# A change to a kernel

A Trainium2 kernel in Tile. Each change is traced through the code before it is run; then its result is given, and at the end why.

## The inputs

The reference program's inputs, by name, type and shape:

~~~text
L0_attn_X: float32 [4, 512, 512]
L0_attn_ln_w: float32 [512]
L0_attn_ln_b: float32 [512]
L0_attn_W_in: float32 [512, 1536]
L0_attn_W_out: float32 [512, 512]
L0_ffn_gate_w: float32 [512, 64]
L0_ffn_bias: float32 [64]
L0_ffn_w_gate: float32 [64, 512, 192]
L0_ffn_w_up: float32 [64, 512, 192]
L0_ffn_w_down: float32 [64, 192, 512]
L0_ffn_ws_gate: float32 [512, 192]
L0_ffn_ws_up: float32 [512, 192]
L0_ffn_ws_down: float32 [192, 512]
~~~

## The kernel

This version passes the check below. Parts that the changes do not touch are left out, as marked.

~~~python
import math
from contextlib import ExitStack
import concourse.bass as bass
import concourse.tile as tile
from concourse import mybir
from concourse.masks import make_identity
from concourse._compat import with_exitstack
F32 = mybir.dt.float32
BF = mybir.dt.bfloat16
U32 = mybir.dt.uint32
I32 = mybir.dt.int32
AF = mybir.ActivationFunctionType
ALU = mybir.AluOpType
AX = mybir.AxisListType
P = 128
B, S, D = 4, 512, 512
T = B * S
NT = T // P
TPB = S // P
DC = D // P
H, DH = 16, 32
HG = P // DH
NC = H // HG
ROT = DH // 2
E, K, F = 64, 6, 192
G, KG = 8, 4
EG = E // G
# ... lines 28 to 30 left out
EPS = 1e-5
SA, SB = 12, 8
XW = D + E
WS, WX = 2, 3
FC = F - P
GA = 6
# ... lines 37 to 43 stand in the diff
        if self.left:
            self.left.pop(0)[1]()
    def short(self):
        if self.left and self.left[0][0] < 1.0:
            self.take()
    def long(self, keep=0):
# ... lines 50 to 58 stand in the diff
    nc = tc.nc
    X = X.flatten_outer_dims()
    out = out.flatten_outer_dims()
    const = ctx.enter_context(tc.tile_pool(name="const", bufs=1))
    small = ctx.enter_context(tc.tile_pool(name="small", bufs=4))
    xp = ctx.enter_context(tc.tile_pool(name="xp", bufs=3))
    wp = ctx.enter_context(tc.tile_pool(name="wp", bufs=WS))
    dram = ctx.enter_context(tc.tile_pool(name="dram", bufs=1, space=bass.MemoryType.DRAM))
    gw = const.tile([P, DC, E], F32, name="gw")
    nc.scalar.dma_start(gw, gate_w.rearrange("(p c) e -> p c e", c=DC))
    bias_h = const.tile([P, E], F32, name="bias_h")
    nc.scalar.dma_start(bias_h, bias.partition_broadcast(P))
    nc.gpsimd.tensor_scalar(bias_h, bias_h, 0.5, None, ALU.add)
    wsgu = const.tile([P, 2, DC, F], F32, name="wsgu")
    wsd = const.tile([FH, 2, D], F32, name="wsd")
    lnw_b = const.tile([P, D], F32, name="lnw_b")
    lnb_b = const.tile([P, D], F32, name="lnb_b")
# ... lines 76 to 80 left out
    before = const.tile([P, P], BF, name="before")
    nc.gpsimd.affine_select(out=before, in_=ones, compare_op=ALU.is_gt, fill=0.0, base=0,
                            pattern=[[1, P]], channel_multiplier=-1)
    ones8 = const.tile([P, G, G], F32, name="ones8")
    nc.gpsimd.memset(ones8, 1.0)
    lower = const.tile([P, G, G], F32, name="lower")
    nc.gpsimd.affine_select(out=lower, in_=ones8, compare_op=ALU.is_gt, fill=0.0, base=0,
                            pattern=[[1, G], [-1, G]], channel_multiplier=0)
    digit_a = const.tile([P, SA, EG], BF, name="digit_a")
    nc.gpsimd.iota(digit_a, pattern=[[1, SA], [0, EG]], base=1, channel_multiplier=0,
                   allow_small_or_imprecise_dtypes=True)
    digit_b = const.tile([P, SB, EG], BF, name="digit_b")
    nc.gpsimd.iota(digit_b, pattern=[[1, SB], [0, EG]], base=0, channel_multiplier=0,
                   allow_small_or_imprecise_dtypes=True)
    part_1 = const.tile([P, 1], F32, name="part_1")
    nc.gpsimd.iota(part_1, pattern=[[0, 1]], base=1, channel_multiplier=1, allow_small_or_imprecise_dtypes=True)
    dump = const.tile([P, 1], F32, name="dump")
# ... lines 98 to 104 stand in the diff
                                pattern=[[-1, EG], [-EG, SA]], channel_multiplier=1)
        nc.vector.tensor_reduce(same, eyes, AX.X, ALU.max)
        band = once.tile([CAP, SA], BF, name="band")
        nc.vector.tensor_reduce(band, eyes.rearrange("p e a -> p a e"), AX.X, ALU.max)
        nc.gpsimd.memset(sel, 0.0)
        for b in range(SB):
# ... lines 111 to 141 stand in the diff
            nc.tensor.matmul(gu[:rows, :2 * F].rearrange("p (w f) -> p w f", w=2),
                             lhsT=bT[:, c, :], rhs=weights[:, :, c, :], start=c == 0, stop=c == DC - 1)
        sg = pool.tile([P, F], F32, tag="sg", name="sg")
        h = pool.tile([P, F], F32, tag="h", name="h")
        nc.scalar.activation(sg[:rows], gu[:rows, 0:F], AF.Tanh, scale=0.5)
        nc.vector.scalar_tensor_tensor(sg[:rows], sg[:rows], 1.0, gu[:rows, 0:F], ALU.add, ALU.mult)
        nc.vector.tensor_mul(h[:rows], sg[:rows], gu[:rows, F:2 * F])
        return h
    xn_d = [dram.tile([T + P, XW], F32, tag=f"xn_d{i}", name=f"xn_d{i}") for i in range(2)]
    total = [[dram.tile([T + P, D], F32, tag=f"total{i}{j}", name=f"total{i}{j}") if (i, j) != (1, 0) else out
              for j in range(2)] for i in range(2)]
    late_d = dram.tile([S, D], F32, tag="late_d", name="late_d")
    def clear(layer, tiles):
        done = [nc.sync.dma_start(total[layer][1][t * P:(t + 1) * P, :], zero[:, :D]).ins for t in tiles]
# ... lines 156 to 162 left out
    SENT = mybir.DependencyInfo(mybir.DependencyClass.Sync, mybir.DependencyReason.DATA)
# ... lines 164 to 174 left out
    def load_now(*args):
        for go in load_pair(*args):
            go()
    class Route:
        def __init__(self, layer):
            self.layer = layer
            self.before_g = const.tile([P, E], BF, tag=f"before{layer}", name="before_g")
            nc.vector.memset(self.before_g, 0.0)
            self.acc = const.tile([CAP, G, 2 * SB, EG], BF, tag="acc", name="acc")
            self.en = const.tile([CAP, E], U32, tag="en", name="en")
            self.stats, self.xn, self.xT, self.lgs, self.h, self.hT = {}, {}, {}, {}, {}, {}
            self.M, self.Ms, self.late = {}, {}, []
        def use(self, rp, psT, psM, xn_bufs, xt_bufs, span):
# ... lines 188 to 195 stand in the diff
            if g not in self.lgs:
                self.lgs[g] = self.rp.tile([P, TPB, E], F32, tag="lgs", name="lgs")
        def row(self, g, xs, i):
            t = g * TPB + i
            xn = self.rp.tile([P, D], F32, tag="xn", name="xn", bufs=self.xn_bufs)
            rs, off = self.stats.pop((g, i))
            nc.scalar.activation(xn.rearrange("p (c q) -> p q c", c=DC), xs[i].rearrange("p (q c) -> p q c", c=DC),
                                 AF.Identity, scale=rs, bias=off)
            nc.sync.dma_start(xn_d[self.layer][t * P:(t + 1) * P, 0:D], xn)
            self.xn[g, i] = xn
        def turn(self, g, i):
            xT = self.xp.tile([P, DC, P], F32, tag="xT", name="xT", bufs=self.xt_bufs)
            transposed(xT, self.xn.pop((g, i)), DC, P, P, self.psT, nc.scalar.copy)
            self.xT[g, i] = xT
        def score(self, g, i):
            lg = self.psM.tile([P, 512], F32, tag="ps", name="lg")
            for c in range(DC):
                nc.tensor.matmul(lg[:, :E], lhsT=self.xT[g, i][:, c, :], rhs=gw[:, c, :],
# ... lines 214 to 219 stand in the diff
                                           ALU.mult, ALU.add)
            gs = sb.rearrange("p t (g e) -> p (t g) e", g=G)
            m1 = rp.tile([P, TPB * G, 4], F32, tag="m1", name="m1", bufs=1)
            m2 = rp.tile([P, TPB * G, 4], F32, tag="m2", name="m2", bufs=1)
            mt = rp.tile([P, TPB * G, 2], F32, tag="mt", name="mt", bufs=1)
            nc.vector.tensor_tensor(m1, gs[:, :, 0:4], gs[:, :, 4:8], ALU.max)
            nc.vector.tensor_tensor(m2, gs[:, :, 0:4], gs[:, :, 4:8], ALU.min)
            for w in (2, 1):
                nc.vector.tensor_tensor(mt[:, :, 0:w], m1[:, :, 0:w], m1[:, :, w:2 * w], ALU.min)
# ... lines 229 to 234 stand in the diff
            own = grp.unsqueeze(3).to_broadcast([P, TPB, G, G])
            gt = rp.tile([P, TPB, G, G], F32, tag="gt", name="gt", bufs=1)
            eq = rp.tile([P, TPB, G, G], F32, tag="eq", name="eq", bufs=1)
            nc.vector.tensor_tensor(gt, other, own, ALU.is_gt)
            nc.vector.tensor_tensor(eq, other, own, ALU.is_equal)
            eqv = eq.rearrange("p t g j -> p t (g j)")
# ... lines 241 to 246 stand in the diff
            inn = rp.tile([P, TPB * G], F32, tag="inn", name="inn")
            off = rp.tile([P, TPB * G], F32, tag="off", name="off")
# ... lines 249 to 254 stand in the diff
            nc.vector.tensor_tensor(sx[:, :, :E].rearrange("p t (g e) -> p t g e", g=G),
# ... lines 256 to 261 stand in the diff
            nc.vector.memset(top[:, :, K:], BIG)
# ... lines 263 to 268 stand in the diff
            nc.vector.tensor_copy(Ms[:, 0, :], self.before_g)
            for i in range(1, TPB):
                nc.vector.tensor_add(Ms[:, i, :], Ms[:, i - 1, :], M[:, i - 1, :])
# ... lines 272 to 277 stand in the diff
            nc.vector.tensor_reduce(den, wt, AX.X, ALU.add)
            nc.vector.reciprocal(den, den)
            nc.vector.tensor_scalar(den, den, W_SCALE, None, ALU.mult)
            nc.vector.tensor_tensor(wt, wt, den.unsqueeze(2).to_broadcast([P, TPB, E]), ALU.mult)
            self.late.append((xn_d[self.layer][g * S:(g + 1) * S, D:XW].rearrange("(t p) e -> p t e", p=P), wt))
        def count(self, g):
            rp, M, Ms = self.rp, self.M.pop(g), self.Ms.pop(g)
            pp = self.psM.tile([P, 512], F32, tag="ps", name="pp")
            n = TPB * E
            nc.tensor.matmul(pp[:, :n], lhsT=before, rhs=M.rearrange("p t e -> p (t e)"), start=True, stop=False)
            nc.tensor.matmul(pp[:, :n], lhsT=ones, rhs=Ms.rearrange("p t e -> p (t e)"), start=False, stop=True)
            ppv = pp[:, :n].rearrange("p (t e) -> p t e", t=TPB)
            q = rp.tile([P, TPB, E], I32, tag="eq", name="q", bufs=1)
            nc.vector.tensor_copy(q, ppv)
            nc.vector.tensor_single_scalar(q, q, SB.bit_length() - 1, ALU.arith_shift_right)
            lo = rp.tile([P, TPB, E], BF, tag="lo", name="lo", bufs=1)
            nc.vector.scalar_tensor_tensor(lo, q, -float(SB), ppv, ALU.mult, ALU.add)
            nc.vector.scalar_tensor_tensor(M, ppv, float(CAP), M, ALU.is_lt, ALU.mult)
            hv = rp.tile([P, TPB, E], BF, tag="hv", name="hv", bufs=1)
            nc.vector.scalar_tensor_tensor(hv, q, 1.0, M, ALU.add, ALU.mult)
            self.hv, self.lo = hv, lo
        def digits(self, g, i):
            rp, n = self.rp, self.span
            hi, lo = [t[:, i:i + n, :].rearrange("p t (g e) -> p (t g) e", g=G) for t in (self.hv, self.lo)]
# ... lines 302 to 319 stand in the diff
                for q in range(h):
                    for j in range(n):
                        r = j * G + k * h + q
                        nc.tensor.matmul(ov[:, q].rearrange("p w e -> p (w e)"),
                                         lhsT=A[:, r].rearrange("p a e -> p (a e)"),
                                         rhs=V[:, r].rearrange("p w b -> p (w b)"), start=j == 0, stop=j == n - 1)
                to = self.acc[:, k * h:(k + 1) * h]
                if g + i == 0:
                    nc.vector.tensor_copy(to, ov)
                else:
                    nc.vector.tensor_tensor(to, ov, to, ALU.add)
        def finish(self):
            Z = self.rp.tile([CAP, 2, SB, G, EG], BF, tag="Z", name="Z", bufs=1)
# ... lines 333 to 351 left out
        def down(self, g, xs, i, to=None):
# ... lines 353 to 363 left out
    def experts(layer, en, extra, psA, psB, psD):
        with ExitStack() as s:
            ep = s.enter_context(tc.tile_pool(name=f"ep{layer}", bufs=2))
            rows = {}
# ... lines 368 to 374 left out
            def turn(e):
                bTs[e] = ep.tile([P, DC, CAP], F32, tag="bT", name="bT", bufs=4)
                transposed(bTs[e], rows[e], DC, P, CAP, psA, nc.vector.tensor_copy)
            def hidden(n):
                wg, wu, _ = loaded[layer, n]
# ... lines 380 to 420 left out
            turn(0)
            turn(1)
            for n in range(E // 2 + 1):
                for e in range(2 * n + GA, min(2 * n + GA + 2, E)):
                    load_rows(e)
                if n + 1 < E // 2:
                    turn(2 * n + 2)
                    turn(2 * n + 3)
                if n < E // 2:
                    hidden(n)
                if n > 0:
                    down(n - 1)
# ... lines 433 to 444 stand in the diff
            xs = []
            for t in range(NT):
                g, i = divmod(t, TPB)
                x = (rp if g == 0 else xp).tile([P, D], F32, tag=f"x{i}", name=f"x{i}", bufs=1 if g == 0 else 3)
                nc.sync.dma_start(x, X[t * P:(t + 1) * P, :])
                if i == 0:
                    xs.append([])
                xs[g].append(x)
                if t == TPB - 1:
                    nc.sync.dma_start(wsgu[:, 0], ws_gate.rearrange("(p c) f -> p c f", c=DC))
# ... lines 455 to 461 stand in the diff
                    route.row(0, xs[0], i)
                    route.turn(0, i)
                if i > 0:
                    route.score(0, i - 1)
            rest = [go for n in range(WS + WX) for go in load_pair(0, n, extra)]
            more = [lambda t=t: clear(0, (t,)) for t in range(NT + 1)]
            more += [lambda: nc.sync.dma_start(rope_sb, rope.rearrange("(i p) c -> p i c", p=P)),
                     lambda: nc.sync.dma_start(lnw_b, ln_w.partition_broadcast(P)),
                     lambda: nc.sync.dma_start(lnb_b, ln_b.partition_broadcast(P))]
            def some(n):
                for todo in (rest, more):
                    for _ in range(min(n, len(todo))):
                        todo.pop(0)()
            for g in range(B):
# ... lines 476 to 482 left out
                for i in range(TPB + 1):
                    if i > 0 and g < B - 1:
                        route.turn_h(g, i - 1)
                    if i < TPB and g < B - 1:
                        route.turn(g + 1, i)
                        route.gate(g, i)
                        route.score(g + 1, i)
                        if i + 1 < TPB:
                            route.row(g + 1, xs[g + 1], i + 1)
                    route.store()
                    some(1)
                    if i == TPB - 1:
                        route.count(g)
                    if i > 0 and g < B - 1:
# ... lines 497 to 509 stand in the diff
                if i > 0:
                    route.turn_h(B - 1, i - 1)
                    route.down(B - 1, xs[B - 1], i - 1, late_d[(i - 1) * P:i * P, :])
            route.store()
    win = []
    for n in range(4):
        if n % 2 == 0:
            slot = wp.tile([P, 4608], F32, tag="w", name="w")
        win.append(slot[:, n % 2 * DC * D:(n % 2 + 1) * DC * D].rearrange("p (c f) -> p c f", c=DC))
        src = W_out if n == 3 else W_in[:, n * D:(n + 1) * D]
        nc.sync.dma_start(win[n], src.rearrange("(c p) f -> p c f", p=P))
    with ExitStack() as s:
        qp = s.enter_context(tc.tile_pool(name="qp", bufs=2))
        ap = s.enter_context(tc.tile_pool(name="ap", bufs=2))
# ... lines 524 to 584 stand in the diff
                    nc.tensor.matmul(pq, lhsT=lTs[i][:, c, :], rhs=win[n][:, c, :],
                                     start=c == 0, stop=c == DC - 1)
                if n == 2:
                    nc.scalar.copy(v[b][:, i, :], pq)
                    return
                qk = ap.tile([P, H, DH], F32, tag="qk", name="qk")
# ... lines 591 to 596 stand in the diff
                    nc.vector.tensor_tensor(
                        rt[:, :, o:ROT:2], qk[:, :, 1 - o:ROT:2],
                        sinb[:, o:ROT:2].unsqueeze(1).to_broadcast([P, H, ROT // 2]), ALU.mult)
                nc.vector.tensor_tensor(qk[:, :, 0:ROT], qk[:, :, 0:ROT], cosb, ALU.mult)
                nc.vector.tensor_add(qk[:, :, 0:ROT], qk[:, :, 0:ROT], rt)
            def heads(i, n):
                to = (qT, kT)[n][b][:, :, i * P:(i + 1) * P]
                if n == 0:
# ... lines 605 to 615 stand in the diff
                if i + 1 < TPB:
                    pieces.append((0.5, lambda i=i: turn(i + 1)))
                pieces.append((3.4, lambda i=i: proj(i, 2)))
# ... lines 619 to 651 stand in the diff
                    pieces.append((0.3, lambda i=i: route.turn_h(b, i - 1)))
                pieces.append((4.3, lambda i=i: gated(i)))
                if i + 1 < TPB:
# ... lines 655 to 678 stand in the diff
            for c in range(NC):
                for q in range(TPB):
                    scs = [psS.tile([P, 2, S], F32, tag="sc", name="sc") for _ in range(2)]
                    for j in range(HG):
                        rows = slice(j * DH, (j + 1) * DH)
                        nc.tensor.matmul(scs[j // 2][:, j % 2, :], lhsT=qT[b][rows, c, q * P:(q + 1) * P],
                                         rhs=kT[b][rows, c, :], start=True, stop=True)
# ... lines 686 to 691 stand in the diff
                                             bias=nmq[:, q, j * DH + c:j * DH + c + 1],
                                             accum_out=sm[:, q, j, c:c + 1])
                    pieces.long(keep)
            nc.scalar.activation(sm, sm, AF.Ln)
            nc.vector.tensor_tensor(nmv[:, :, :, 0:NC], nmv[:, :, :, 0:NC], sm, ALU.subtract)
        def rows_of_sums(b):
            nmT[b] = qp.tile([P, S], F32, tag="nmT", name="nmT", bufs=1)
            ps = psT.tile([P, 512], F32, tag="ps", name="ps_m")
            for q in range(TPB):
                nc.tensor.transpose(ps[:, q * P:(q + 1) * P], nmq[:, q, :], ident)
            nc.scalar.copy(nmT[b], ps)
        def context(b, pieces, room):
            cx = {}
            def scores(c, kt):
                scs = [psS.tile([P, 2, S], F32, tag="sc", name="sct") for _ in range(2)]
                for j in range(HG):
                    rows = slice(j * DH, (j + 1) * DH)
                    nc.tensor.matmul(scs[j // 2][:, j % 2, :], lhsT=kT[b][rows, c, kt * P:(kt + 1) * P],
                                     rhs=qT[b][rows, c, :], start=True, stop=False)
                for j in range(HG):
                    rows = slice(j * DH, j * DH + NC)
# ... lines 713 to 720 left out
            def values(c, kt, pTs):
# ... lines 722 to 727 left out
                for j in range(HG):
                    h = c * HG + j
                    nc.tensor.matmul(cx[c][j * DH:(j + 1) * DH, :], lhsT=v[b][:, kt, h * DH:(h + 1) * DH],
                                     rhs=pTs[j // 2][:, j % 2, :], start=kt == 0, stop=kt == TPB - 1)
                if kt == TPB - 1:
                    nc.vector.tensor_copy(qT[b][:, c, :], cx.pop(c))
            held = None
            for c in range(NC):
                for kt in range(TPB):
                    scs = scores(c, kt)
                    pieces.short()
                    pTs = exps(scs)
# ... lines 740 to 789 stand in the diff
                work.take()
                work.take()
            if b + 2 == B:
# ... lines 793 to 803 stand in the diff
            p[1]()
        load_now(1, 1, None)
    with ExitStack() as s:
        extra = s.enter_context(tc.tile_pool(name="wx1", bufs=WX))
        for n in range(WS, WS + WX):
            load_now(1, n, extra)
        psA = s.enter_context(tc.tile_pool(name="psA1", bufs=2, space=bass.MemoryType.PSUM))
        psB = s.enter_context(tc.tile_pool(name="psB1", bufs=2, space=bass.MemoryType.PSUM))
        psD = s.enter_context(tc.tile_pool(name="psD1", bufs=4, space=bass.MemoryType.PSUM))
        with ExitStack() as f:
            g = B - 1
            route.use(f.enter_context(tc.tile_pool(name="rp2", bufs=1)), psA, psD, TPB, TPB, TPB)
            for tiles in ((0, 1), (2, 3)):
                route.begin(g, xs[g], tiles)
                for i in tiles:
                    route.row(g, xs[g], i)
            for i in range(TPB + 1):
                if i < TPB:
                    route.turn(g, i)
                if i > 0:
                    route.score(g, i - 1)
            route.choose(g)
            for i in range(TPB):
                route.gate(g, i)
                route.turn_h(g, i)
                if i > 0:
# ... lines 830 to 835 stand in the diff
            route.store()
        experts(1, route.en, extra, psA, psB, psD)
        for t in range(NT):
            rows = slice(t * P, (t + 1) * P)
            nc.gpsimd.dma_start(out[rows, :], total[1][1][rows, :], accum_op=ALU.add, max_dma_last_dim=D)
# ... lines 841 to 843 left out
def _rope_table():
    import numpy as np
    f = np.float32
    inv = f(1.0) / np.power(f(10000.0), np.arange(0, ROT, 2, dtype=f) / f(ROT)).astype(f)
    ang = np.arange(S, dtype=f)[:, None] * inv[None, :]
# ... lines 849 to 851 left out
def kernel(**inputs):
# ... lines 853 to 861 left out
    for name, a in given.items():
        arrays[f"in_{name}_dram"] = a
        args.append(nc.dram_tensor(f"in_{name}_dram", a.shape, _mybir.dt.from_np(a.dtype), kind="ExternalInput").ap())
    args.append(nc.dram_tensor("out_0_dram", (B, S, D), _mybir.dt.float32, kind="ExternalOutput").ap())
# ... lines 866 to 869 left out
~~~

## The check

Each version is built for the chip and then run in the instruction-level simulator with its race detector on. The run must end, and the outputs must be finite and agree with the reference within bounds. A version can fail by a data race, a semaphore race, a deadlock, NaN or inf, wrong values, a read of memory that it has not written, or a refusal by the build. The simulator fills memory that was never written with NaN and refuses most reads of bytes that still belong to an earlier tile. Tile gives a tile its slot at its first write; tiles of one tag take their slots in the order in which the code first writes them, while other ready work may be reordered; a deadlock over slots is found when the kernel is built. The race detector takes semaphore waits and drains, with what follows from them, as order. Queue order serves between TensorE's matmuls and transposes, except in the row-tile case below; on another engine it does not order a compute instruction's write after an earlier compute instruction's read, whatever the distance. It also counts as data races, when nothing orders them, two engines on one PSUM bank and 32-partition quadrant, reads included; two matmuls from different row tiles of one tiling mode into one bank and quadrant; and two Pool instructions in which different Q7 cores both read or both write the same 16 partitions, the cores being counted from each operand's start partition. A wait on an engine's compute instruction covers its earlier compute instructions. Most reads of SBUF or PSUM bytes last written under another tensor's name are refused, padding included.

## Change 1, to the kernel above

~~~diff
--- before.py
+++ after.py
@@ -37,7 +37,7 @@
 W_SCALE = 0.25 * 2.5
 class Pieces:
     def __init__(self):
-        self.left = []
+        self.left, self.deferred, self.later = [], [], []
     def add(self, pieces):
         self.left.extend(pieces)
     def take(self):
@@ -50,9 +50,16 @@
         if sum(p[0] >= 1.0 for p in self.left) > keep:
             self.short()
             self.take()
+    def flush(self, n=0):
+        todo, self.deferred = self.deferred + self.later[:n], []
+        del self.later[:n]
+        for go in todo:
+            go()
     def all(self):
         while self.left:
             self.take()
+            self.flush()
+        self.flush(len(self.later))
 @with_exitstack
 def macaron_kernel(ctx: ExitStack, tc: tile.TileContext, X, ln_w, ln_b, W_in, W_out, gate_w, bias,
                    w_gate, w_up, w_down, ws_gate, ws_up, ws_down, rope, out):
@@ -98,7 +105,15 @@
     nc.gpsimd.iota(dump, pattern=[[0, 1]], base=T + 1, channel_multiplier=1, allow_small_or_imprecise_dtypes=True)
     same = const.tile([CAP, EG], BF, name="same")
     sel = const.tile([CAP, SB, SA, SB], BF, name="sel")
+    pick = const.tile([P, NC, P], F32, name="pick")
     with tc.tile_pool(name="once", bufs=1) as once:
+        pick1 = once.tile([P, NC, P], F32, name="pick1")
+        nc.gpsimd.memset(pick1, 1.0)
+        nc.gpsimd.memset(pick, 0.0)
+        for j in range(HG):
+            nc.gpsimd.affine_select(out=pick[j * DH:j * DH + DH], in_=pick1[j * DH:j * DH + DH],
+                                    compare_op=ALU.is_equal, fill=0.0, base=0,
+                                    pattern=[[-1, NC], [0, P]], channel_multiplier=1)
         eyes = once.tile([CAP, EG, SA], BF, name="eyes")
         nc.gpsimd.affine_select(out=eyes, in_=ones[:CAP, :EG * SA].rearrange("p (e a) -> p e a", e=EG),
                                 compare_op=ALU.is_equal, fill=0.0, base=0,
@@ -111,31 +126,38 @@
             nc.gpsimd.tensor_copy(sel[:, b, :, b], band)
     zero = const.tile([P, XW], F32, name="zero")
     nc.gpsimd.memset(zero, 0.0)
-    def norm_stats(rows, own=""):
-        n = len(rows)
-        def stat(name, *dims, dtype=F32):
-            return small.tile([P, n, *dims], dtype, tag=name + own, name=name)
-        st, mv, v, c, rs = stat("st", 6), stat("mv", 2), stat("v"), stat("c"), stat("rs")
-        half = stat("half", dtype=I32)
+    def row_stats(rows, own=""):
+        mv = small.tile([P, len(rows), 2], F32, tag="mv" + own, name="mv")
         for i, r in enumerate(rows):
-            nc.vector.bn_stats(st[:, i, :], r)
-            nc.vector.bn_aggr(mv[:, i, :], st[:, i, :])
-        nc.vector.tensor_scalar(v, mv[:, :, 1], EPS, None, ALU.add)
+            st = small.tile([P, 6], F32, tag="st", name="st")
+            nc.vector.bn_stats(st, r)
+            nc.vector.bn_aggr(mv[:, i, :], st)
+        return mv
+    def rsqrt(v, n):
+        c, rs = (small.tile([P, n], F32, tag=f"{t}{n}", name=t) for t in ("c", "rs"))
+        half = small.tile([P, n], I32, tag=f"half{n}", name="half")
         nc.vector.tensor_single_scalar(half, v.bitcast(I32), 1, ALU.arith_shift_right)
         nc.vector.tensor_scalar(rs.bitcast(I32), half, -1.0, float(0x5f3759df), ALU.mult, ALU.add)
         for _ in range(3):
             nc.vector.scalar_tensor_tensor(c, rs, -0.5, rs, ALU.mult, ALU.mult)
             nc.vector.tensor_mul(c, c, v)
             nc.vector.scalar_tensor_tensor(rs, c, 1.5, rs, ALU.add, ALU.mult)
-        return mv, rs
-    def normalize(dst, src, mv, rs, i):
-        nc.vector.tensor_scalar(dst, src, mv[:, i, 0:1], rs[:, i:i + 1], ALU.subtract, ALU.mult)
+        return rs
+    def norm_stats(mv, n):
+        v = small.tile([P, n], F32, tag=f"v{n}", name="v")
+        nc.vector.tensor_scalar(v, mv[:, :, 1], EPS, None, ALU.add)
+        return rsqrt(v, n)
+    def both_stats(mv, n):
+        v = small.tile([P, 2, n], F32, tag=f"vv{n}", name="vv")
+        nc.vector.tensor_scalar(v[:, 0], mv[:, :, 1], EPS, None, ALU.add)
+        nc.vector.tensor_scalar(v[:, 1], mv[:, :, 1], 1.0 + EPS, EPS * EPS, ALU.mult, ALU.add)
+        return rsqrt(v.rearrange("p w n -> p (w n)"), 2 * n)
     def transposed(dst, src, n, w, rows, pool, copy):
         ps = pool.tile([P, 512], F32, tag="ps", name="ps_t")
         view = ps[:w, :n * rows].rearrange("p (c r) -> p c r", c=n)
         for c in range(n):
             nc.tensor.transpose(view[:, c, :], src[:, c * w:(c + 1) * w], ident[:rows, :rows])
-        copy(dst, view)
+        return copy(dst, view)
     def gate_up(bT, weights, rows, psum, pool):
         gu = psum.tile([P, 512], F32, tag="ps", name="gu")
         for c in range(DC):
@@ -188,8 +210,11 @@
             self.rp, self.psT, self.psM, self.span = rp, psT, psM, span
             self.xn_bufs, self.xt_bufs, self.xp = xn_bufs, xt_bufs, rp
         def begin(self, g, xs, tiles=range(TPB)):
-            mv, rs = norm_stats([xs[i] for i in tiles], "r")
-            off = small.tile([P, len(tiles)], F32, tag="off", name="off")
+            self.ready(g, row_stats([xs[i] for i in tiles], "r"), tiles)
+        def ready(self, g, mv, tiles=range(TPB)):
+            n = len(tiles)
+            rs = norm_stats(mv, n)
+            off = small.tile([P, n], F32, tag="off", name="off")
             self.begun = nc.vector.scalar_tensor_tensor(off, mv[:, :, 0], -1.0, rs, ALU.mult, ALU.mult).ins
             for k, i in enumerate(tiles):
                 self.stats[g, i] = rs[:, k:k + 1], off[:, k:k + 1]
@@ -214,6 +239,9 @@
                                  start=c == 0, stop=c == DC - 1)
             nc.scalar.activation(self.lgs[g][:, i, :], lg[:, :E], AF.Tanh, scale=0.5)
         def choose(self, g):
+            for _ in self.choices(g):
+                pass
+        def choices(self, g):
             rp, tanhs = self.rp, self.lgs[g]
             sb = rp.tile([P, TPB, E], F32, tag="sb", name="sb", bufs=1)
             nc.vector.scalar_tensor_tensor(sb, tanhs, 0.5, bias_h.unsqueeze(1).to_broadcast([P, TPB, E]),
@@ -229,6 +257,7 @@
                 nc.vector.tensor_tensor(m1[:, :, 0:w], m1[:, :, 0:w], m1[:, :, w:2 * w], ALU.max)
                 nc.vector.tensor_tensor(m2[:, :, 0:w], m2[:, :, 0:w], m2[:, :, w:2 * w], ALU.max)
                 nc.vector.tensor_tensor(m2[:, :, 0:w], m2[:, :, 0:w], mt[:, :, 0:w], ALU.max)
+            yield
             grp = rp.tile([P, TPB, G], F32, tag="grp", name="grp")
             nc.vector.tensor_add(grp.rearrange("p t g -> p (t g)"), m1[:, :, 0], m2[:, :, 0])
             other = grp.unsqueeze(2).to_broadcast([P, TPB, G, G])
@@ -241,6 +270,7 @@
             nc.vector.tensor_tensor(
                 eqv, eqv, lower.rearrange("p g j -> p (g j)").unsqueeze(1).to_broadcast([P, TPB, G * G]),
                 ALU.mult)
+            yield
             nc.vector.tensor_add(gt, gt, eq)
             rank = rp.tile([P, TPB, G], F32, tag="rank", name="rank")
             nc.vector.tensor_reduce(rank, gt, AX.X, ALU.add)
@@ -249,6 +279,7 @@
             rankf = rank.rearrange("p t g -> p (t g)")
             nc.vector.tensor_scalar(inn, rankf, float(KG), None, ALU.is_lt)
             nc.vector.tensor_scalar(off, rankf, float(KG), NEG, ALU.is_ge, ALU.mult)
+            yield
             nc.vector.tensor_tensor(gs, gs, inn.unsqueeze(2).to_broadcast([P, TPB * G, EG]), ALU.mult)
             sx = rp.tile([P, TPB, E + 8 - K], F32, tag="gt", name="sx", bufs=1)
             nc.vector.memset(sx[:, :, E:], BIG)
@@ -256,6 +287,7 @@
                                     sb.rearrange("p t (g e) -> p t g e", g=G),
                                     off.rearrange("p (t g) -> p t g", t=TPB).unsqueeze(3).to_broadcast([P, TPB, G, EG]),
                                     ALU.add)
+            yield
             top = rp.tile([P, TPB, 8], F32, tag="top", name="top")
             for i in range(TPB):
                 nc.vector.max(top[:, i, :], sx[:, i, :E])
@@ -263,6 +295,7 @@
             sy = rp.tile([P, TPB, E + 8 - K], F32, tag="eq", name="sy", bufs=1)
             for i in range(TPB):
                 nc.vector.match_replace(sy[:, i, :], top[:, i, :], sx[:, i, :], 0.5 * BIG)
+            yield
             M = rp.tile([P, TPB, E], BF, tag="M", name="M", bufs=2)
             nc.vector.tensor_tensor(M, sx[:, :, :E], sy[:, :, :E], ALU.not_equal)
             Ms = rp.tile([P, TPB, E], BF, tag="Ms", name="Ms", bufs=2)
@@ -272,6 +305,7 @@
             if g < NT // TPB - 1:
                 nc.vector.tensor_add(self.before_g, Ms[:, TPB - 1, :], M[:, TPB - 1, :])
             self.M[g], self.Ms[g] = M, Ms
+            yield
             wt = rp.tile([P, TPB, E], F32, tag="sb", name="wt", bufs=1)
             nc.vector.scalar_tensor_tensor(wt, tanhs, 1.0, M, ALU.add, ALU.mult)
             den = rp.tile([P, TPB], F32, tag="den", name="den")
@@ -302,18 +336,21 @@
             A = rp.tile([P, n * G, SA, EG], BF, tag="A", name="A", bufs=1)
             nc.vector.tensor_tensor(A, hi.unsqueeze(2).to_broadcast([P, n * G, SA, EG]),
                                     digit_a.unsqueeze(1).to_broadcast([P, n * G, SA, EG]), ALU.is_equal)
-            L = rp.tile([P, n * G, SB, EG], BF, tag="L", name="L", bufs=1)
+            self.L = L = rp.tile([P, n * G, SB, EG], BF, tag="L", name="L", bufs=1)
             nc.vector.tensor_tensor(L, lo.unsqueeze(2).to_broadcast([P, n * G, SB, EG]),
                                     digit_b.unsqueeze(1).to_broadcast([P, n * G, SB, EG]), ALU.is_equal)
-            V = rp.tile([P, n * G, 2, SB * EG], BF, tag="V", name="V", bufs=1)
-            Lf = L.rearrange("p t b e -> p t (b e)")
+            self.A = A
+        def tokens(self, g, i):
+            n = self.span
+            V = self.rp.tile([P, n * G, 2, SB * EG], BF, tag="V", name="V", bufs=1)
+            Lf = self.L.rearrange("p t b e -> p t (b e)")
             nc.scalar.activation(V[:, :, 0, :], Lf, AF.Copy, scale=part_1)
             for j in range(n):
                 r = slice(j * G, (j + 1) * G)
                 nc.scalar.activation(V[:, r, 1, :], Lf[:, r, :], AF.Copy, scale=float(g * TPB + i + j))
-            self.AV = A, V
+            self.V = V
         def spread(self, g, i):
-            (A, V), n, h = self.AV, self.span, G // 2
+            A, V, n, h = self.A, self.V, self.span, G // 2
             for k in range(2):
                 o = self.psM.tile([P, 512], F32, tag="ps", name="o")
                 ov = o[:CAP].rearrange("p (g w e) -> p g w e", g=h, e=EG)
@@ -433,12 +470,21 @@
                     if n + WS + WX - 1 < E // 2:
                         load_now(layer, n + WS + WX - 1, extra)
     ctx.enter_context(tc.manual_schedule(engines={mybir.EngineType.PE}))
+    xas = {}
+    def load(b, i):
+        x = xp.tile([P, D], F32, tag=f"x{i}", name=f"x{i}")
+        rows = slice((b * TPB + i) * P, (b * TPB + i + 1) * P)
+        nc.sync.dma_start(x, total[0][0][rows, :])
+        for more in (total[0][1][rows, :], late_d[i * P:(i + 1) * P, :])[:1 + (b == B - 1)]:
+            nc.gpsimd.dma_start(x, more, accum_op=ALU.add, max_dma_last_dim=D)
+        xas.setdefault(b, []).append(x)
     with ExitStack() as s:
         extra = s.enter_context(tc.tile_pool(name="wx0", bufs=WX))
         psA = s.enter_context(tc.tile_pool(name="psA", bufs=2, space=bass.MemoryType.PSUM))
         psB = s.enter_context(tc.tile_pool(name="psB", bufs=2, space=bass.MemoryType.PSUM))
         psD = s.enter_context(tc.tile_pool(name="psD", bufs=4, space=bass.MemoryType.PSUM))
         late = s.enter_context(tc.tile_pool(name="late", bufs=1))
+        late2 = s.enter_context(tc.tile_pool(name="late2", bufs=1))
         with ExitStack() as f:
             rp = f.enter_context(tc.tile_pool(name="rp0", bufs=2))
             f.enter_context(tc.manual_schedule(engines={mybir.EngineType.SP}))
@@ -455,7 +501,7 @@
                     nc.sync.dma_start(wsgu[:, 1], ws_up.rearrange("(p c) f -> p c f", c=DC))
                     nc.sync.dma_start(wsd, ws_down.rearrange("(c p) d -> p c d", p=FH))
             route = Route(0)
-            route.use(rp, psA, psD, 2, 2 * TPB, 2)
+            route.use(rp, psA, psD, 2, TPB + 1, 2)
             route.begin(0, xs[0])
             for i in range(TPB + 1):
                 if i < TPB:
@@ -497,13 +543,17 @@
                         route.down(g, xs[g], i - 1)
                 for i in range(0, TPB, route.span):
                     route.digits(g, i)
+                    route.tokens(g, i)
                     route.spread(g, i)
             route.finish()
             route.store()
             some(len(more))
         experts(0, route.en, extra, psA, psB, psD)
         with ExitStack() as f:
-            route.use(f.enter_context(tc.tile_pool(name="rp3", bufs=TPB)), psA, psD, 1, 1, 1)
+            f.enter_context(tc.manual_schedule(engines={mybir.EngineType.SP}))
+            route.use(late2, psA, psD, 1, 1, 1)
+            for i in range(TPB):
+                load(0, i)
             for i in range(TPB + 1):
                 if i < TPB:
                     route.gate(B - 1, i)
@@ -524,61 +574,48 @@
         rp = s.enter_context(tc.tile_pool(name="rp1", bufs=1))
         psS = s.enter_context(tc.tile_pool(name="psS", bufs=3, space=bass.MemoryType.PSUM))
         psT = s.enter_context(tc.tile_pool(name="psT", bufs=2, space=bass.MemoryType.PSUM))
-        s.enter_context(tc.manual_schedule(engines={mybir.EngineType.Activation}))
+        s.enter_context(tc.manual_schedule(engines={mybir.EngineType.Activation, mybir.EngineType.DVE}))
         route = Route(1)
         route.use(rp, psT, psT, 1, 3, 2)
-        pick1 = ap.tile([P, NC, P], F32, tag="qk", name="pick1")
-        nc.gpsimd.memset(pick1, 1.0)
-        pick = qp.tile([P, NC, P], F32, name="pick", bufs=1)
-        nc.gpsimd.memset(pick, 0.0)
-        for j in range(HG):
-            nc.gpsimd.affine_select(out=pick[j * DH:j * DH + DH], in_=pick1[j * DH:j * DH + DH],
-                                    compare_op=ALU.is_equal, fill=0.0, base=0,
-                                    pattern=[[-1, NC], [0, P]], channel_multiplier=1)
         nmq = qp.tile([P, TPB, P], F32, name="nmq", bufs=1)
-        nc.gpsimd.memset(nmq, 0.0)
+        nc.vector.memset(nmq, 0.0)
         nmv = nmq.rearrange("p q (j r) -> p q j r", j=HG)
-        xs, stats, qT, kT, v, nmT, rowed = {}, {}, {}, {}, {}, {}, {}
-        def collect(b, i):
-            x = xp.tile([P, D], F32, tag=f"x{i}", name=f"x{i}")
-            rows = slice((b * TPB + i) * P, (b * TPB + i + 1) * P)
-            nc.sync.dma_start(x, total[0][0][rows, :])
-            for more in (total[0][1][rows, :], late_d[i * P:(i + 1) * P, :])[:1 + (b == B - 1)]:
-                odd = ap.tile([P, D], F32, tag="odd", name="odd")
-                nc.sync.dma_start(odd, more)
-                nc.vector.tensor_add(x, x, odd)
-            xs.setdefault(b, []).append(x)
+        xs, stats, qT, kT, v, nmT, keyed = xas, {}, {}, {}, {}, {}, {}
+        work = Pieces()
         def places(b):
             qT[b] = qp.tile([P, DC, S], F32, tag="qT", name="qT")
             kT[b] = qp.tile([P, DC, S], F32, tag="kT", name="kT")
             v[b] = qp.tile([P, TPB, D], F32, tag="v", name="v")
-        def first(b, tiles):
-            mv, rs = norm_stats([xs[b][i] for i in tiles], "f")
-            off, up = (small.tile([P, len(tiles)], F32, tag=t, name=t) for t in ("foff", "up"))
-            nc.vector.scalar_tensor_tensor(off, mv[:, :, 0], -1.0, rs, ALU.mult, ALU.mult)
-            nc.vector.tensor_scalar(up, rs, 1.0, None, ALU.add)
+        def first(b, mv, tiles):
+            n = len(tiles)
+            rs = both_stats(mv, n)
+            off, up = (small.tile([P, n], F32, tag=f"{t}{n}", name=t) for t in ("foff", "up"))
+            nc.vector.scalar_tensor_tensor(off, mv[:, :, 0], -1.0, rs[:, 0:n], ALU.mult, ALU.mult)
+            nc.vector.tensor_scalar(up, rs[:, 0:n], 1.0, None, ALU.add)
             for k, i in enumerate(tiles):
-                stats[b, i] = [t[:, k:k + 1] for t in (rs, off, up)]
-        def norm(b, i):
-            rs, off, up = stats[b, i]
-            nc.scalar.activation(v[b][:, i, :], xs[b][i], AF.Identity, scale=rs, bias=off)
-            nc.scalar.activation(xs[b][i], xs[b][i], AF.Identity, scale=up, bias=off)
-        def second(b, tiles):
-            mv, rs = norm_stats([v[b][:, i, :] for i in tiles], "s")
-            for k, i in enumerate(tiles):
-                stats[b, i] = mv[:, k:k + 1], rs[:, k:k + 1]
-        def qkv(b, lead=True):
-            ls, lns, lTs, qks = [v[b][:, i, :] for i in range(TPB)], {}, {}, {}
+                stats[b, i] = mv[:, k, 0:1], rs[:, n + k:n + k + 1], off[:, k:k + 1], up[:, k:k + 1]
+        def summed(b):
+            held = []
+            for tiles in ((0, 1), (2, 3)):
+                work.later.append(lambda tiles=tiles: held.append(row_stats([xs[b][i] for i in tiles], "f")))
+            for k, tiles in enumerate(((0, 1), (2, 3))):
+                work.later.append(lambda k=k, tiles=tiles: first(b, held[k], tiles))
+        def qkv(b):
+            lns, lTs, qks = {}, {}, {}
             def row(i):
-                l, (mv, rs) = ls[i], stats[b, i]
+                if b == 0:
+                    first(b, row_stats(xs[b][i:i + 1], "f"), (i,))
+                while (b, i) not in stats:
+                    work.flush(1)
+                m, rr, _, _ = stats[b, i]
                 lns[i] = ap.tile([P, D], F32, tag="row", name="ln")
-                nc.vector.scalar_tensor_tensor(lns[i], l, mv[:, 0, 0:1], lnw_b, ALU.subtract, ALU.mult)
-                return nc.vector.scalar_tensor_tensor(lns[i], lns[i], rs[:, 0:1], lnb_b, ALU.mult, ALU.add).ins
+                nc.vector.scalar_tensor_tensor(lns[i], xs[b][i], m, lnw_b, ALU.subtract, ALU.mult)
+                nc.vector.scalar_tensor_tensor(lns[i], lns[i], rr, lnb_b, ALU.mult, ALU.add)
             def turn(i):
                 lTs[i] = ap.tile([P, DC, P], F32, tag="lT", name="lT")
                 transposed(lTs[i], lns.pop(i), DC, P, P, psT, nc.scalar.copy)
             def proj(i, n):
-                if n == 0 and lead and i + 1 < TPB:
+                if n == 0 and i + 1 < TPB:
                     row(i + 1)
                 pq = psT.tile([P, 512], F32, tag="ps", name="pq")
                 for c in range(DC):
@@ -591,6 +628,8 @@
                 rt = ap.tile([P, H, ROT], F32, tag="rt", name="rt")
                 qks[i, n] = qk.rearrange("p h d -> p (h d)")
                 nc.scalar.copy(qks[i, n], pq)
+                work.deferred.append(lambda: turned(i, qk, rt))
+            def turned(i, qk, rt):
                 cosb = rope_sb[:, i, 0:ROT].unsqueeze(1).to_broadcast([P, H, ROT])
                 sinb = rope_sb[:, i, ROT:2 * ROT]
                 for o in range(2):
@@ -605,11 +644,10 @@
                     transposed(to, qks.pop((i, n)), DC, P, P, psT, lambda d, f: nc.scalar.activation(
                         d, f, AF.Copy, scale=1.0 / math.sqrt(DH)))
                 else:
-                    transposed(to, qks.pop((i, n)), DC, P, P, psT, nc.scalar.copy)
-            if not lead:
-                rowed[b] = row
-            pieces = [(0.1, lambda: row(0))] if lead else []
-            pieces.append((0.5, lambda: turn(0)))
+                    keyed[b] = transposed(to, qks.pop((i, n)), DC, P, P, psT, nc.scalar.copy).ins
+                    _, _, off, up = stats[b, i]
+                    nc.scalar.activation(xs[b][i], xs[b][i], AF.Identity, scale=up, bias=off)
+            pieces = [(0.1, lambda: row(0)), (0.5, lambda: turn(0))]
             for i in range(TPB):
                 pieces.append((3.4, lambda i=i: proj(i, 0)))
                 pieces.append((3.4, lambda i=i: proj(i, 1)))
@@ -619,33 +657,42 @@
                 pieces.append((0.5, lambda i=i: heads(i, 0)))
                 pieces.append((0.5, lambda i=i: heads(i, 1)))
             return pieces
-        def project(b, then=None):
+        def project(b):
             def part(q):
                 po = psT.tile([P, 512], F32, tag="ps", name="po")
                 for c in range(NC):
                     nc.tensor.matmul(po, lhsT=qT[b][:, c, q * P:(q + 1) * P], rhs=win[3][:, c, :],
                                      start=c == 0, stop=c == NC - 1)
                 nc.vector.tensor_add(xs[b][q], xs[b][q], po)
-                if then is not None:
-                    norm(then, q)
-                    if q % 2:
-                        second(then, (q - 1, q))
             return [(3.4, lambda q=q: part(q)) for q in range(TPB)]
+        def begun(b):
+            held = []
+            for tiles in ((0, 1), (2, 3)):
+                work.later.append(lambda tiles=tiles: held.append(row_stats([xs[b][i] for i in tiles], "r")))
+            for k, tiles in enumerate(((0, 1), (2, 3))):
+                work.later.append(lambda k=k, tiles=tiles: route.ready(b, held[k], tiles))
         def behind(b, then=None):
+            chosen = []
             def scored(i):
                 route.score(b, i)
                 if i + 1 < TPB:
                     route.row(b, xs[b], i + 1)
                 else:
-                    route.choose(b)
+                    steps = route.choices(b)
+                    chosen.append(lambda: next(steps, None))
+                    work.later[:0] = chosen * 7
             def gated(i):
                 route.store()
                 if i > 0:
                     route.down(b, xs[b], i - 1)
                 route.gate(b, i)
                 if i > 1 and then is not None:
-                    collect(then, i - 2)
-            pieces = [(0.5, lambda: route.turn(b, 0))]
+                    load(then, i - 2)
+            def first_row():
+                while (b, 0) not in route.stats:
+                    work.flush(1)
+                route.row(b, xs[b], 0)
+            pieces = [(0.1, first_row), (0.5, lambda: route.turn(b, 0))]
             for i in range(TPB):
                 pieces.append((1.4, lambda i=i: scored(i)))
                 if i > 0:
@@ -655,24 +702,26 @@
                     pieces.append((0.5, lambda i=i: route.turn(b, i + 1)))
             def last():
                 route.down(b, xs[b], TPB - 1)
+                while work.later and work.later[0] in chosen:
+                    work.flush(1)
                 route.store()
                 route.count(b)
+                if then is not None:
+                    load(then, 2)
+                    load(then, 3)
             def spread(i):
                 if i > 0:
                     route.spread(b, i - route.span)
                 if i < TPB:
                     route.digits(b, i)
-                if then is not None:
-                    if i == 0:
-                        collect(then, 2)
-                        collect(then, 3)
-                        first(then, (0, 1))
-                    elif i == 2:
-                        first(then, (2, 3))
+                if i == 0 and then is not None:
+                    summed(then)
             pieces.append((0.3, lambda: route.turn_h(b, TPB - 1)))
             pieces.append((1.7, last))
             for i in range(0, TPB + 1, route.span):
                 pieces.append((0.6, lambda i=i: spread(i)))
+                if i < TPB:
+                    pieces.append((1.0, lambda i=i: route.tokens(b, i)))
             return pieces
         def sums(b, pieces, keep):
             sm = qp.tile([P, TPB, HG, NC], F32, tag="sm", name="sm")
@@ -686,6 +735,7 @@
                     for pair in range(2):
                         nc.vector.tensor_reduce(nmv[:, q, 2 * pair:2 * pair + 2, c], scs[pair], AX.X, ALU.max,
                                                 negate=True)
+                    pieces.flush(2)
                     pieces.short()
                     for j in range(HG):
                         nc.scalar.activation(scs[j // 2][:, j % 2, :], scs[j // 2][:, j % 2, :], AF.Exp,
@@ -740,50 +790,34 @@
                     if held is not None:
                         values(*held)
                     pieces.long()
+                    pieces.flush(2)
                     held = (c, kt, pTs)
             values(*held)
-        work = Pieces()
         places(0)
-        work.add(qkv(0, False))
-        last = None
+        work.add(qkv(0))
         for i in range(TPB):
-            with ExitStack() as f:
-                if last is not None:
-                    f.enter_context(tc.issue_after(last))
-                collect(0, i)
-                first(0, (i,))
-                norm(0, i)
-                second(0, (i,))
-                last = rowed[0](i)
-        for i in range(TPB):
-            with tc.issue_after(last):
-                collect(1, i)
-        work.all()
-        with tc.issue_after(last):
-            first(1, range(TPB))
-            places(1)
-            for i in range(TPB):
-                norm(1, i)
-            second(1, range(TPB))
-        mark = small.tile([P, 1], F32, tag="mark", name="mark")
-        started = nc.vector.tensor_copy(mark, kT[0][:, DC - 1, S - 1:S]).ins
+            load(1, i)
+        while work.left:
+            work.take()
+            work.flush()
+        summed(1)
+        places(1)
         for ins in clear(1, range(NT + 1)):
-            tc.add_manual_dep(ins, started.name, SENT, reason="behind the loads of the sums")
+            tc.add_manual_dep(ins, keyed[0].name, SENT, reason="behind the loads of the sums")
         rest = (1.0, lambda: None)
         for b in range(B):
             if b > 0:
                 if b + 1 < B:
                     places(b + 1)
-                work.add(project(b - 1, b + 1 if b + 1 < B else None))
+                work.add(project(b - 1))
+                work.add([(0.1, lambda b=b: begun(b - 1))])
             if b + 1 < B:
                 work.add(qkv(b + 1))
             if b == B - 1:
-                work.add([rest, (1.0, lambda: (route.begin(b - 1, xs[b - 1]), route.row(b - 1, xs[b - 1], 0))), rest])
-                work.add(behind(b - 1))
+                work.add([rest, rest])
+            if b > 0:
+                work.add(behind(b - 1, b + 2 if b + 2 < B else None)[:1 if b < B - 1 else None])
             sums(b, work, 2)
-            if 0 < b < B - 1:
-                route.begin(b - 1, xs[b - 1])
-                route.row(b - 1, xs[b - 1], 0)
             if b < B - 1:
                 work.all()
             else:
@@ -793,11 +827,10 @@
                 load_now(1, 0, None)
             rows_of_sums(b)
             if b == 0:
-                work.add([(0.1, lambda i=i: collect(2, i)) for i in range(TPB)])
-                work.add([rest] * 4 + [(0.1, lambda: first(2, range(TPB)))])
+                work.add([(0.1, lambda i=i: load(2, i)) for i in range(TPB)])
+                work.add([rest] * 4 + [(0.1, lambda: summed(2))])
             elif b < B - 1:
-                work.add([rest, rest])
-                work.add(behind(b - 1, b + 2 if b + 2 < B else None))
+                work.add(behind(b - 1, b + 2 if b + 2 < B else None)[1:])
             context(b, work, b in (0, B - 1))
             work.all()
         for p in project(B - 1):
@@ -830,6 +863,7 @@
                     route.down(g, xs[g], i - 1)
             route.count(g)
             route.digits(g, 0)
+            route.tokens(g, 0)
             route.down(g, xs[g], TPB - 1)
             route.spread(g, 0)
             route.finish()
~~~

### Trace

1. The diff, hunk by hunk.
 - `Pieces` gains `deferred`, `later` and `flush`; `all` flushes.
 - `pick` moves to `const`, `pick1` to `once`.
 - `norm_stats` splits into `row_stats`, `rsqrt`, `norm_stats`, `both_stats`, with `small` tags keyed by width; `transposed` returns its copy.
 - `begin` splits off `ready`; `choose` drives the generator `choices`.
 - `digits` splits off `tokens` (V on ScalarE).
 - `load` replaces `collect`: one sync DMA, then accumulating gpsimd DMAs into tag `x{i}`.
 - `late2` replaces `rp3` (bufs 4 to 1); layer 0's xT slots go from 8 to 5.
 - DVE joins the manual schedule of the attention stage.
 - `first`, `qkv`, `project`, `behind`, `sums`, `context` and the driver loop are re-timed; the last stage calls `tokens`.

2. `pick`: `memset` of 1.0 and 0.0, then four `affine_select` on 32-partition blocks, all before any reader. `pick1` is 4*128*4 = 2048 bytes, in a scope that closes; `pick` is the same size and leaves `qp`. `odd` (two 2 KiB slots) and three 2 KiB xT slots in `rp0` go. The total cannot be formed; growth is small.

3. Does the single norm equal two norms? With variance v, the first output has variance v/(v+e), so the composed factor is 1/sqrt(v + e*v + e*e). `1.0 + EPS, EPS * EPS` gives exactly that. `row` forms ((x-m)*lnw)*rr + lnb. The residual x + (x-m)*rs is `scale=up, bias=off`, with up = rs+1 and off = -m*rs. For n=2, `rs[:, 0:n]` is the first norm and `rs[:, n+k]` the second, matching v[:,0] and v[:,1]. Values agree.

4. Is `xs` overwritten too early? The in-place ACTIVATE sits in `heads(i, 1)`. `row(i)` runs earlier in code, and its `while (b, i) not in stats` forces the statistics first. Tile tracks the write after read. This closes.

5. Can a `while` spin for ever? For b=1, `summed(1)` queues four entries; row 0 consumes three (two `row_stats`, then `first` for 0,1), and row 2 gets the fourth. `summed(2)` is a piece of `context(0)`, `summed(3)` runs in `spread(0)` of `behind(0, 3)` in `context(1)`; both contexts end in `work.all()`, which empties `later`. `first_row` needs `begun(b-1)`, added ahead of it in the same list. All end.

6. Can `heads(i, 0)` transpose qk before `turned`? `proj` is 3.4, so `short` never takes it; within `long` only the closing `take` does. In `sums` the next action on the list follows `pieces.flush(2)`. If `sums` ends right after `proj(i, 1)`, `all` takes `turn` or `proj(i, 2)`, flushes, and only then reaches `heads`. `qkv(0)` flushes after every take. At i=3, `proj(3, 2)` still stands between. Rotation always precedes.

7. `choices` has six yields, so seven `next` calls finish it; `chosen * 7` holds seven. They go to the front of `later`, and `last` drains while the front is in `chosen`, before `store` and `count`. Hence `self.M[g]` and `late` exist. `behind` is called twice for b=1 and 2, but `[:1]` uses only `first_row` and `[1:]` the rest, so no piece doubles.

8. `digits(0)`, `tokens(0)`, then `spread(2)` does `route.spread(b, 0)` before `digits(2)` replaces `self.A`; `tokens(2)` follows, and `spread(4)` spreads 2. Layer 0 and the last stage call `tokens` between the two. V is written before its matmuls everywhere.

9. `small` slots under a fixed DVE order: batch 0 takes four one-row tiles of `mvf`, `rs2`, `foff1`, `up1`, exactly four slots. Batches 1 and 2 take two each of `mvf`, `rs4`, `foff2`, `up2`; batch 3 reuses batch 1's after `qkv(1)` was finished by `all`. `ready` takes two of `rs2` per batch, read by `row` before the second next batch. No DVE write waits on a reader placed later.

10. xT with five slots: `turn(0, 0..3)` fills four and `turn(1, 0)` the fifth. `turn(1, 1)` needs xT[0,0], whose last reader `gate(0, 0)` precedes it. The same holds at each i. Batch 3 needs only four at once.

11. `late2` with one slot: does `gate(1)` write `h` while `turn_h(0)`, later in code, still reads it? The DVE product for h[1] waits for the transposes of h[0]. On PE those come after `gate(1)`'s matmuls, which fill PSUM and need no `h`; they then run on h[0]. DVE is not manual in this scope, and psA/psD have 2 and 4 slots. No cycle appears in the printed lines; the body of `gate` is left out.

12. `load`: the sync DMA writes x, the accumulate on gpsimd depends on it, and batch 3's second accumulate depends on the first. The Trainium skill's DMA page allows accumulation only from GpSimd and warns that an overlapping write is lost; Tile's semaphores separate them. Slots of `x{i}`: three. Layer 0's g=1, 2, 3 hold them; `load(0)` takes g=1's, `load(1)` g=2's, `load(2)` g=3's, after the late `down`. `load(3, 0)` in `gated(2)` follows `down(0)` in `gated(1)`; `load(3, 2)` and `load(3, 3)` follow `down(3)` in `last`. SP's manual order puts `load(0)` before the late stores, and those loads wait only for earlier work.

13. DVE, ACT and PE in fixed order: step t+1 does scores on PE, reduce on DVE, then `turned`, whose qk copy ScalarE issued in step t. PE's transpose follows in code. Every cross-engine wait points backward in code. `qk` has two slots, and the next pair follows both `heads`. The `project` adds precede `begun`'s statistics; `places(b+1)` reuses qT[b-1] only after `project(b-1)` has read it.

14. `keyed[0]` is the copy of `heads(3, 1)`, set before the dependency is added. `nmq`'s memset on VectorE is fp32 in SBUF, legal, and precedes the reduces.

15. Nothing fails on the printed lines. The riskiest new access is `turn_h` reading h from the single-slot `late2`, closed by the transposes not needing h[1]; next is the deferred rotation, closed by `flush` ahead of each short piece. A pass is forecast, with left-out bodies as the remaining doubt.

Verdict before the run: it passes the check (chance of passing: 73 in 100).

### Result

The version passed the check.

## Why change 1 passed

A near version produced NaN or inf:

~~~text
NonfiniteError: den_7319 has 47 nonfinite elements, 9.1796875%
~~~

From that version to this one (the hunks that bear on the fault; 5 others are left out):

~~~diff
--- before.py
+++ after.py
@@ -682,4 +673,5 @@
                 work.later.append(lambda k=k, tiles=tiles: route.ready(b, held[k], tiles))
         def behind(b, then=None):
+            chosen = []
             def scored(i):
                 route.score(b, i)
@@ -688,5 +680,6 @@
                 else:
                     steps = route.choices(b)
-                    work.later[:0] = [lambda: next(steps, None)] * 8
+                    chosen.append(lambda: next(steps, None))
+                    work.later[:0] = chosen * 7
             def gated(i):
                 route.store()
@@ -710,5 +703,5 @@
             def last():
                 route.down(b, xs[b], TPB - 1)
-                while b not in route.M:
+                while work.later and work.later[0] in chosen:
                     work.flush(1)
                 route.store()
~~~

The easiest place to break is the split of `choose` into the generator `choices`. `self.M[g], self.Ms[g] = M, Ms` stands before the sixth `yield`; `wt`, `den` and the append to `self.late` form the seventh part. `count` then overwrites M in place: `scalar_tensor_tensor(M, ppv, float(CAP), M, ALU.is_lt, ALU.mult)`. The weights must therefore be formed first. The passing `last` drains with `while work.later and work.later[0] in chosen`, so all seven parts are issued before `route.count(b)`.

The near version drained with `while b not in route.M`, which ends after six parts, since the sixth sets `self.M[g]`. At two parts per flush, four are done when `last` starts; the loop issues two more. The seventh then followed `count` and read the capped M. A token whose six experts were all over capacity has `wt` zero throughout, sum 0, and `reciprocal` gives inf. The message names `den`, and 47 of the P times TPB = 512 elements is its 9.1796875%. That these are such tokens is likely; the message does not say which they are. The rule is the code's own: tracked dependencies follow the order in which the code issues reads and writes, so a read issued after the overwrite gets the new M.

On a chip. No chip run of this version is shown, and a pass in the simulator leaves that open.

The trace in hindsight. The forecast was right. Step 7 decided it: six yields, seven calls, a drain before `store` and `count`. It gave only that M and `late` exist, not that `count` overwrites the M which `wt` reads.

Step 5 is false in "row 0 consumes three (two `row_stats`, then `first` for 0,1), and row 2 gets the fourth". In `sums(0)`, `pieces.flush(2)` runs both `row_stats` before `short` takes `row(0)`, which runs one entry; the next `flush(2)` runs the fourth before row 2.

Step 11 rested on the left-out `gate`. The pass settles, for the checker, its slot doubt and the space total that step 2 left open.

To carry over. When a routine is cut into deferred parts, check that the drain before an in-place overwrite waits for the last part that reads the buffer, and not for a flag that an earlier part sets.
